# A change to a kernel

A Trainium2 kernel in Tile for eight cores. Each change is traced through the code before it is run; then its result is given, and at the end why.

## The inputs

From the reference program:

~~~python
kernel_name = 'mk_conv_seq_d2_conv_nchw256_17440b'
~~~

The reference program's inputs, by name, type and shape, before any split over the cores:

~~~text
x: bfloat16 [2, 256, 64, 64]
L0_conv_w_qkv: bfloat16 [768, 256]
L0_conv_w_proj: bfloat16 [256, 256]
L1_conv_g_w: bfloat16 [256, 256]
L1_conv_g_b: bfloat16 [256]
L1_conv_theta_w: bfloat16 [64, 64]
L1_conv_theta_b: bfloat16 [64]
L1_conv_phi_w: bfloat16 [64, 192]
L1_conv_phi_b: bfloat16 [64]
L1_conv_W_w: bfloat16 [256, 256]
L1_conv_W_b: bfloat16 [256]
L1_conv_bn_gamma: bfloat16 [256]
L1_conv_bn_beta: bfloat16 [256]
L1_conv_bn_mean: bfloat16 [256]
L1_conv_bn_var: bfloat16 [256]
~~~

## The kernel

This version passes the check below. Lines that stand in the diff are not repeated here, as marked.

~~~python
from concourse import bass, mybir
# ... lines 2 to 14 stand in the diff
    def __init__(self, tc, ins, outs):
        self.tc, self.nc, self.ins, self.out = tc, tc.nc, ins, outs[0]
    def open_pools(self, stack):
        tc = self.tc
        self.cp = stack.enter_context(tc.sbuf_pool(name="const", bufs=1))
        self.wp = stack.enter_context(tc.sbuf_pool(name="work", bufs=2))
        self.pp = stack.enter_context(tc.sbuf_pool(name="pexp", bufs=5))
        self.sp = stack.enter_context(tc.psum_pool(name="spsum", bufs=2))
        self.ap = stack.enter_context(tc.psum_pool(name="acc", bufs=1))
# ... lines 24 to 29 stand in the diff
        pid = nc.sync.partition_id()
        self.xs = [[cp.tile([128, 2, 1024], BF, name=f"x{b}_{j}") for j in range(4)] for b in range(2)]
        xv = [x[b].rearrange("(hf p) h w -> p hf (h w)", hf=2) for b in range(2)]
        def ldx(b, j, lo, hi, eng):
            eng.dma_start(out=self.xs[b][j][:, :, lo:hi], in_=xv[b][:, :, 1024 * j + lo:1024 * j + hi])
        w3 = cp.tile([96, 256], BF, name="w3")
        self.w3 = w3
        wq = ins["L0_conv_w_qkv"].rearrange("(t h r) c -> t h r c", t=3, h=8)
        ldx(0, 0, 0, 512, nc.scalar)
        for t in range(3):
# ... lines 40 to 46 stand in the diff
        nc.sync.dma_start(out=self.vt[12:13, 0:64], in_=ins["L1_conv_phi_b"].rearrange("(a p) -> a p", a=1))
        nc.sync.dma_start(out=self.vt[12:13, 64:128], in_=ins["L1_conv_theta_b"].rearrange("(a p) -> a p", a=1))
        def nat(nm):
            t = cp.tile([128, 2, 256], BF, name="n_" + nm)
            nc.sync.dma_start(out=t[:], in_=ins[nm].rearrange("(a p) c -> p a c", a=2))
            return t
        self.wp_n, self.g_n, self.W_n = nat("L0_conv_w_proj"), nat("L1_conv_g_w"), nat("L1_conv_W_w")
        self.pt_n = cp.tile([128, 256], BF, name="pt_n")
        nc.gpsimd.memset(self.pt_n[:], 0.0)
        nc.sync.dma_start(out=self.pt_n[0:64, 64:256], in_=ins["L1_conv_phi_w"][:, :])
        nc.sync.dma_start(out=self.pt_n[64:128, 0:64], in_=ins["L1_conv_theta_w"][:, :])
        for j in range(4):
            ldx(1, j, 0, 1024, nc.sync)
        self.xo = [cp.tile([128, 2, 4, 128], BF, name=f"xo{b}") for b in range(2)]
        for b in range(2):
            for hf in range(2):
                src = x[b].rearrange("(hf p) h w -> p hf (h w)", hf=2)[:, hf].rearrange("p (e r t) -> p e r t", e=4, r=8)
                nc.sync.dma_start(out=self.xo[b][:, hf, :, :], in_=src[:, :, bass.ds(pid, 1), :].rearrange("p e r t -> p e (r t)"))
    def tiles(self):
        cp, nc = self.cp, self.nc
        self.ident = cp.tile([128, 128], BF, name="ident")
        make_identity(nc, self.ident[:])
# ... lines 69 to 105 stand in the diff
        vT = T([128, 13], "vT", F32)
        self.vT = vT
        ps = self.scr([128, 16], BF)
        nc.tensor.transpose(ps[:, 0:13], self.vt[:, :], self.ident[0:13, 0:13])
        nc.vector.tensor_copy(out=vT[:], in_=ps[:, 0:13])
# ... lines 111 to 139 stand in the diff
                    nc.tensor.transpose(ps[:, ch, 128 * oh:128 * oh + 128], src[:, oh, 128 * ch:128 * ch + 128], self.ident[:])
            nc.vector.tensor_copy(out=dst[:], in_=ps[:])
            yield
        self.ptT = T([128, 2, 128], "ptT")
        ps = self.scr([128, 2, 128], BF)
        for ch in range(2):
            nc.tensor.transpose(ps[:, ch, :], self.pt_n[:, 128 * ch:128 * ch + 128], self.ident[:])
        nc.vector.tensor_copy(out=self.ptT[:], in_=ps[:])
        yield
        ps = self.scr([128, 2])
        for oh in range(2):
            for ch in range(2):
# ... lines 152 to 256 stand in the diff
        nc.vector.tensor_scalar(out=nm[:], in0=m[:], scalar1=-1.0, scalar2=None, op0=ALU.mult)
        ps = self.scr([128, 512])
# ... lines 259 to 375 stand in the diff
        for v in gen:
            yield v
def kernel(tc, ins, outs):
    from contextlib import ExitStack
    k = Kernel(tc, ins, outs)
# ... lines 381 to 392 stand in the diff
~~~

## The check

Each version is built for the chip and then run in the instruction-level simulator with its race detector on. The run must end, and the outputs must be finite and agree with the reference within bounds. A version can fail by a data race, a semaphore race, a deadlock, NaN or inf, wrong values, a read of memory that it has not written, or a refusal by the build. The simulator fills memory that was never written with NaN and refuses most reads of bytes that still belong to an earlier tile. Tile gives a tile its slot at its first write; tiles of one tag take their slots in the order in which the code first writes them, while other ready work may be reordered; a deadlock over slots is found when the kernel is built.

## Change 1, to the kernel above

~~~diff
--- before.py
+++ after.py
@@ -2,13 +2,16 @@
 from concourse.masks import make_identity
 BF = mybir.dt.bfloat16
 F32 = mybir.dt.float32
+I32 = mybir.dt.int32
+U16 = mybir.dt.uint16
 ACTF = mybir.ActivationFunctionType
 ALU = mybir.AluOpType
 AX = mybir.AxisListType
 ENG = mybir.EngineType
 GROUPS = [list(range(8))]
 SCALE = 32.0 ** -0.5
-PAYW = 324
+SAFE = 40.0
+SUPERS = [(0, 1, 2), (3, 4, 5), (6, 7)]
 def input_shard_spec():
     return {}
 class Kernel:
@@ -24,6 +27,10 @@
         self.rp = stack.enter_context(tc.psum_pool(name="scr", bufs=1))
     def scr(self, shape, dt=F32):
         return self.rp.tile(shape, dt, tag="scr", name="scr")
+    def stile(self):
+        return self.sp.tile([128, 3, 512], F32, tag="s", name="s")
+    def ptile(self):
+        return self.pp.tile([128, 3, 512], BF, tag="p", name="p")
     def loads(self):
         nc, cp, ins = self.nc, self.cp, self.ins
         x = ins["x"]
@@ -40,7 +47,7 @@
             nc.sync.dma_start(out=w3[32 * t:32 * t + 32, :], in_=wq[t, bass.ds(pid, 1), :, :].rearrange("h r c -> (h r) c"))
         ldx(0, 0, 512, 1024, nc.scalar)
         for j in range(1, 4):
-            ldx(0, j, 0, 1024, nc.sync if j % 2 else nc.scalar)
+            ldx(0, j, 0, 1024, nc.sync)
         self.vt = cp.tile([13, 128], BF, name="vt")
         for i, nm in enumerate(["g_b", "W_b", "bn_gamma", "bn_beta", "bn_mean", "bn_var"]):
             nc.sync.dma_start(out=self.vt[2 * i:2 * i + 2, :], in_=ins["L1_conv_" + nm].rearrange("(a p) -> a p", a=2))
@@ -69,37 +76,46 @@
         T = lambda shape, name, dt=BF: cp.tile(shape, dt, name=name)
         self.wq4 = T([128, 2, 128], "wq4")
         self.wk4 = T([128, 2, 128], "wk4")
+        self.wqk = T([128, 2, 64], "wqk")
         self.wv = T([128, 2, 32], "wv")
-        self.Q = [[T([128, 512], f"q{b}_{j}") for j in range(8)] for b in range(2)]
-        self.K = [[T([128, 512], f"k{b}_{j}") for j in range(8)] for b in range(2)]
-        self.V = [[T([128, 4, 64], f"v{b}_{j}") for j in range(8)] for b in range(2)]
+        self.Q = [T([128, 4096], f"q{b}") for b in range(2)]
+        self.K = [T([128, 4096], f"k{b}") for b in range(2)]
+        self.V = [T([128, 32, 33], f"v{b}") for b in range(2)]
         for b in range(2):
-            for j in range(8):
-                nc.gpsimd.memset(self.V[b][j][:, :, 32:64], 1.0)
+            nc.gpsimd.memset(self.V[b][:, :, 32:33], 1.0)
         R4 = lambda f: [[f(b, e) for e in range(4)] for b in range(2)]
-        self.att_s = {}
-        self.att_r = R4(lambda b, e: T([32, 8, 128], f"ar{b}{e}"))
-        self.pay = R4(lambda b, e: T([32, PAYW], f"pay{b}{e}"))
-        self.kvk = R4(lambda b, e: [T([128, PAYW], f"kv{b}{e}{k}") for k in range(2)])
+        self.att_s = R4(lambda b, e: T([128, 8, 32], f"as{b}{e}"))
+        self.att_r = R4(lambda b, e: T([128, 8, 32], f"ar{b}{e}"))
+        self.kvr = R4(lambda b, e: T([128, 8, 96], f"kv{b}{e}"))
+        self.kp = [T([128, 3, 32], f"kp{i}") for i in range(2)]
+        self.ones = T([128, 128], "ones")
+        nc.gpsimd.memset(self.ones[:], 1.0)
+        for i in range(2):
+            nc.gpsimd.memset(self.kp[i][64:65, 2, :], 1.0)
+        self.gwa = [[T([128, 2, 257], f"gw{b}{e}") for e in range(4)] for b in range(2)]
         for b in range(2):
             for e in range(4):
-                nc.gpsimd.memset(self.pay[b][e][:], 1.0)
+                nc.gpsimd.memset(self.gwa[b][e][:, :, 256:257], 1.0)
         self.x1 = R4(lambda b, e: T([128, 2, 128], f"x1{b}{e}"))
         self.th = [T([65, 512], f"th{b}") for b in range(2)]
-        self.phiA = [T([65, 1024], f"ph{b}") for b in range(2)]
-        self.osb = [T([128, 4, 2, 128], f"osb{b}") for b in range(2)]
-        self.fin = [T([128, 8, 1024], f"fin{b}") for b in range(2)]
+        self.osb = R4(lambda b, e: T([128, 2, 128], f"osb{b}{e}"))
+        self.fin = R4(lambda b, e: T([128, 8, 256], f"fin{b}{e}"))
         self.mx = [T([128, 4, 4], f"mx{b}", F32) for b in range(2)]
+        self.nrm = T([128, 4, 4], "nrm", F32)
+        self.attx = T([128, 32, 32], "attx")
+        nc.gpsimd.memset(self.attx[:], 0.0)
+        self.mask = T([128, 128], "mask", U16)
     def prep_qkv(self):
         nc = self.nc
+        ps = self.scr([128, 2, 96], BF)
         for hf in range(2):
-            ps = self.scr([128, 96], BF)
-            nc.tensor.transpose(ps[:, :], self.w3[:, 128 * hf:128 * hf + 128], self.ident[0:96, 0:96])
-            for w4, o in ((self.wq4, 0), (self.wk4, 32)):
-                nc.vector.tensor_copy(
-                    out=w4[:, hf, :].rearrange("p (r d) -> p r d", r=4),
-                    in_=ps[:, o:o + 32].unsqueeze(1).to_broadcast([128, 4, 32]))
-            nc.vector.tensor_copy(out=self.wv[:, hf, :], in_=ps[:, 64:96])
+            nc.tensor.transpose(ps[:, hf, :], self.w3[:, 128 * hf:128 * hf + 128], self.ident[0:96, 0:96])
+        for w4, o in ((self.wq4, 0), (self.wk4, 32)):
+            nc.vector.tensor_copy(
+                out=w4[:].rearrange("p c (r d) -> p c r d", r=4),
+                in_=ps[:, :, o:o + 32].unsqueeze(2).to_broadcast([128, 2, 4, 32]))
+        nc.vector.tensor_copy(out=self.wv[:], in_=ps[:, :, 64:96])
+        nc.vector.tensor_copy(out=self.wqk[:], in_=ps[:, :, 0:64])
     def prep_rest(self):
         nc, cp = self.nc, self.cp
         T = lambda shape, name, dt=BF: cp.tile(shape, dt, name=name)
@@ -111,29 +127,21 @@
         gb = T([128, 2], "gb16")
         nc.vector.tensor_copy(out=gb[:], in_=ps[:, 0:2])
         s = T([128, 2], "s_bn", F32)
+        half = T([128, 2], "half", F32)
+        nc.gpsimd.memset(half[:], -0.5)
         nc.vector.tensor_scalar(out=s[:], in0=vT[:, 10:12], scalar1=1e-5, scalar2=None, op0=ALU.add)
-        nc.scalar.activation(out=s[:], in_=s[:], func=ACTF.Sqrt)
-        nc.vector.reciprocal(s[:], s[:])
+        nc.gpsimd.tensor_tensor(out=s[:], in0=s[:], in1=half[:], op=ALU.pow)
+        yield
         nc.vector.tensor_tensor(out=s[:], in0=s[:], in1=vT[:, 4:6], op=ALU.mult)
         tb = T([128, 2], "tb", F32)
         self.tb = tb
         nc.vector.tensor_tensor(out=tb[:], in0=vT[:, 2:4], in1=vT[:, 8:10], op=ALU.subtract)
         nc.vector.tensor_tensor(out=tb[:], in0=tb[:], in1=s[:], op=ALU.mult)
         nc.vector.tensor_tensor(out=tb[:], in0=tb[:], in1=vT[:, 6:8], op=ALU.add)
-        yield
-        self.wpT = T([32, 8, 256], "wpT")
-        for hg in range(2):
-            ps = self.scr([32, 4, 256], BF)
-            for h in range(4):
-                for oh in range(2):
-                    c = (4 * hg + h) * 32
-                    nc.tensor.transpose(ps[:, h, 128 * oh:128 * oh + 128], self.wp_n[:, oh, c:c + 32], self.ident[:])
-            nc.vector.tensor_copy(out=self.wpT[:, 4 * hg:4 * hg + 4, :], in_=ps[:])
-            yield
         for oh in range(2):
             nc.vector.tensor_scalar(out=self.W_n[:, oh, :], in0=self.W_n[:, oh, :], scalar1=s[:, oh:oh + 1], scalar2=None, op0=ALU.mult)
-        self.gT, self.WsT = T([128, 2, 256], "gT"), T([128, 2, 256], "WsT")
-        for dst, src in ((self.gT, self.g_n), (self.WsT, self.W_n)):
+        self.wpT, self.gT, self.WsT = T([128, 2, 256], "wpT"), T([128, 2, 256], "gT"), T([128, 2, 256], "WsT")
+        for dst, src in ((self.wpT, self.wp_n), (self.gT, self.g_n), (self.WsT, self.W_n)):
             ps = self.scr([128, 2, 256], BF)
             for ch in range(2):
                 for oh in range(2):
@@ -152,105 +160,204 @@
                 nc.tensor.matmul(ps[:, oh:oh + 1], self.WsT[:, ch, 128 * oh:128 * oh + 128], gb[:, ch:ch + 1], start=ch == 0, stop=ch == 1)
         nc.vector.tensor_tensor(out=tb[:], in0=tb[:], in1=ps[:, 0:2], op=ALU.add)
         yield
+        self.gwT, self.pwT = T([128, 2, 256], "gwT"), T([128, 2, 128], "pwT")
+        for dst, w, n in ((self.gwT, self.gT, 256), (self.pwT, self.ptT, 128)):
+            ps = self.scr([128, 2, n])
+            for ch in range(2):
+                for kh in range(2):
+                    nc.tensor.matmul(ps[:, ch, :], self.wp_n[:, kh, 128 * ch:128 * ch + 128], w[:, kh, :], start=kh == 0, stop=kh == 1)
+            nc.vector.tensor_copy(out=dst[:], in_=ps[:])
+            yield
     def xslice(self, b, j, ch, lo, n):
         return self.xs[b][j // 2][:, ch, 512 * (j % 2) + lo:512 * (j % 2) + lo + n]
-    def do_q(self, b, j, w=None, dst=None):
-        nc = self.nc
-        w, dst = (w or self.wq4), (dst or self.Q)
+    def proj(self, ps, b, j, w):
+        for ch in range(2):
+            self.nc.tensor.matmul(ps, w[:, ch, :], self.xslice(b, j, ch, 0, 512), start=ch == 0, stop=ch == 1)
+    def do_direct(self, kind, b, j):
+        w, dst = (self.wq4, self.Q) if kind == "q" else (self.wk4, self.K)
         ps = self.scr([128, 512])
-        for ch in range(2):
-            nc.tensor.matmul(ps[:], w[:, ch, :], self.xslice(b, j, ch, 0, 512), start=ch == 0, stop=ch == 1)
-        nc.vector.tensor_copy(out=dst[b][j][:], in_=ps[:])
-    def do_k(self, b, j):
-        self.do_q(b, j, self.wk4, self.K)
+        self.proj(ps[:], b, j, w)
+        self.nc.vector.tensor_copy(out=dst[b][:, 512 * j:512 * j + 512], in_=ps[:])
+    def do_qk(self, b, j):
+        nc = self.nc
+        ps = self.scr([64, 512])
+        self.proj(ps[:], b, j, self.wqk)
+        st = self.wp.tile([64, 512], BF, name="stage")
+        nc.vector.tensor_copy(out=st[:], in_=ps[:])
+        for r in range(4):
+            for i, dst in enumerate((self.Q, self.K)):
+                nc.sync.dma_start(out=dst[b][32 * r:32 * r + 32, 512 * j:512 * j + 512], in_=st[32 * i:32 * i + 32, :])
     def do_v(self, b, j):
         nc = self.nc
         ps = self.scr([128, 4, 32])
         for kt in range(4):
             for ch in range(2):
                 nc.tensor.matmul(ps[:, kt, :], self.xslice(b, j, ch, 128 * kt, 128), self.wv[:, ch, :], start=ch == 0, stop=ch == 1)
-        nc.vector.tensor_copy(out=self.V[b][j][:, :, 0:32], in_=ps[:])
-    def evac(self, b, c, acc):
+        nc.vector.tensor_copy(out=self.V[b][:, 4 * j:4 * j + 4, 0:32], in_=ps[:])
+    def norms(self, b):
         nc, wp = self.nc, self.wp
-        t1 = wp.tile([64, 512], F32, name="ev1", bufs=1)
-        nc.vector.tensor_copy(out=t1[:], in_=acc[64:128, :])
-        t2 = wp.tile([64, 512], F32, name="ev2", bufs=1)
-        nc.vector.tensor_tensor(out=t2[:], in0=acc[0:64, :], in1=t1[:], op=ALU.add)
-        tr = wp.tile([32, 16, 32], F32, name="ev3", bufs=1)
-        nc.vector.transpose(tr[:].rearrange("p a b -> p (a b)"), t2[32:64, :])
-        rc = wp.tile([32, 16], F32, name="ev4")
-        nc.vector.reciprocal(rc[:], tr[:, :, 0])
-        bc = wp.tile([32, 16, 32], F32, name="ev5", bufs=1)
-        nc.vector.tensor_copy(out=bc[:], in_=rc[:].unsqueeze(2).to_broadcast([32, 16, 32]))
-        rb = wp.tile([32, 512], F32, name="ev6", bufs=1)
-        nc.vector.transpose(rb[:], bc[:].rearrange("p a b -> p (a b)"))
-        if c % 2 == 0:
-            self.att_s[b, c // 2] = wp.tile([32, 8, 128], BF, name="att_s")
-        dst = self.att_s[b, c // 2][:].rearrange("p s f -> p (s f)")[:, 512 * (c % 2):512 * (c % 2) + 512]
-        nc.vector.tensor_tensor(out=dst, in0=t2[0:32, :], in1=rb[:], op=ALU.mult)
+        for i, t in enumerate((self.Q, self.K)):
+            for q in range(4):
+                sq = wp.tile([32, 1024], BF, name="sq")
+                nc.gpsimd.tensor_tensor(out=sq[:], in0=t[b][0:32, 1024 * q:1024 * q + 1024], in1=t[b][0:32, 1024 * q:1024 * q + 1024], op=ALU.mult)
+                yield
+                ps = self.scr([128, 8])
+                for k in range(8):
+                    nc.tensor.matmul(ps[:, k:k + 1], sq[:, 128 * k:128 * k + 128], self.ones[0:32, 0:1], start=True, stop=True)
+                nc.vector.tensor_reduce(out=self.nrm[:, 2 * b + i, q:q + 1], in_=ps[:], axis=AX.X, op=ALU.max)
+                yield
+    def flag(self):
+        nc, wp = self.nc, self.wp
+        n16 = wp.tile([128, 4], F32, name="n16", bufs=1)
+        nc.vector.tensor_reduce(out=n16[:], in_=self.nrm[:], axis=AX.X, op=ALU.max)
+        nb = wp.tile([128, 4], BF, name="nb", bufs=1)
+        nc.vector.tensor_scalar(out=nb[:], in0=n16[:], scalar1=1.01, scalar2=None, op0=ALU.mult)
+        ps = self.scr([1, 4, 128], BF)
+        for i in range(4):
+            nc.tensor.transpose(ps[:, i, :], nb[:, i:i + 1], self.ident[:])
+        m = wp.tile([1, 4], F32, name="fm", bufs=1)
+        nc.vector.tensor_reduce(out=m[:], in_=ps[:], axis=AX.X, op=ALU.max)
+        yield
+        pr = wp.tile([1, 2], F32, name="fp", bufs=1)
+        mv = m[:].rearrange("p (b i) -> p b i", b=2)
+        nc.vector.tensor_tensor(out=pr[:], in0=mv[:, :, 0], in1=mv[:, :, 1], op=ALU.mult)
+        ok = wp.tile([1, 2], F32, name="fo", bufs=1)
+        nc.vector.tensor_scalar(out=ok[:], in0=pr[:], scalar1=(SAFE / SCALE) ** 2, scalar2=None, op0=ALU.is_le)
+        bad = wp.tile([1, 1], F32, name="fb", bufs=1)
+        nc.vector.tensor_tensor(out=bad[:], in0=ok[:, 0:1], in1=ok[:, 1:2], op=ALU.mult)
+        nc.vector.tensor_scalar(out=bad[:], in0=bad[:], scalar1=-1.0, scalar2=1.0, op0=ALU.mult, op1=ALU.add)
+        fi = wp.tile([1, 1], I32, name="fi", bufs=1)
+        nc.vector.tensor_copy(out=fi[:], in_=bad[:])
+        b16 = wp.tile([1, 1], BF, name="fb16", bufs=1)
+        nc.vector.tensor_copy(out=b16[:], in_=bad[:])
+        ps = self.scr([128, 1])
+        nc.tensor.matmul(ps[:], self.ones[0:1, :], b16[:], start=True, stop=True)
+        nc.vector.tensor_copy(out=self.mask[:], in_=ps[:].to_broadcast([128, 128]))
+        self.fi = fi
+        yield
+    def fallback(self):
+        nc, tc, wp = self.nc, self.tc, self.wp
+        fv = nc.values_load(self.fi[0:1, 0:1], engines=(ENG.PE, ENG.Activation, ENG.DVE), min_val=0, max_val=1)
+        with tc.If(fv > 0):
+            for b in range(2):
+                with tc.For_i(0, 32) as i:
+                    s, p = self.stile(), self.ptile()
+                    q = self.Q[b][0:32, bass.ds(i * 128, 128)]
+                    mx = wp.tile([128, 8], F32, name="fmx", bufs=1)
+                    for k in range(8):
+                        nc.tensor.matmul(s[:, 0, :], q, self.K[b][0:32, 512 * k:512 * k + 512], start=True, stop=True)
+                        nc.vector.tensor_reduce(out=mx[:, k:k + 1], in_=s[:, 0, :], axis=AX.X, op=ALU.max)
+                    nm = wp.tile([128, 1], F32, name="fnm", bufs=1)
+                    nc.vector.tensor_reduce(out=nm[:], in_=mx[:], axis=AX.X, op=ALU.max)
+                    nc.vector.tensor_scalar(out=nm[:], in0=nm[:], scalar1=-SCALE, scalar2=None, op0=ALU.mult)
+                    for k in range(8):
+                        nc.tensor.matmul(s[:, 0, :], q, self.K[b][0:32, 512 * k:512 * k + 512], start=True, stop=True)
+                        nc.scalar.activation(out=p[:, 0, :], in_=s[:, 0, :], func=ACTF.Exp, scale=SCALE, bias=nm[:])
+                        tp = self.scr([128, 4, 128], BF)
+                        for a in range(4):
+                            nc.tensor.transpose(tp[:, a, :], p[:, 0, 128 * a:128 * a + 128], self.ident[:])
+                        pt = p[:, 1, :].rearrange("p (a q) -> p a q", a=4)
+                        nc.vector.tensor_copy(out=pt, in_=tp[:])
+                        for a in range(4):
+                            nc.tensor.matmul(s[:, 1, 0:33], pt[:, a, :], self.V[b][:, 4 * k + a, :], start=k + a == 0, stop=k == 7 and a == 3)
+                    r = wp.tile([128, 1], F32, name="fr", bufs=1)
+                    nc.vector.reciprocal(r[:], s[:, 1, 32:33])
+                    nc.vector.tensor_scalar(out=self.attx[:, bass.ds(i, 1), :].rearrange("p a d -> p (a d)"), in0=s[:, 1, 0:32], scalar1=r[:], scalar2=None, op0=ALU.mult)
+                if b == 0:
+                    for e in range(4):
+                        nc.vector.tensor_copy(out=self.att_s[0][e][:], in_=self.attx[:, 8 * e:8 * e + 8, :])
+    def evac(self, b, cs, acc):
+        nc, wp = self.nc, self.wp
+        n = len(cs)
+        rc = wp.tile([128, 3, 4], F32, name="rc")
+        nc.vector.reciprocal(rc[:, 0:n, :], acc[:, 0:n, :, 32])
+        for i, c in enumerate(cs):
+            dst = self.att_s[b][c // 2][:, 4 * (c % 2):4 * (c % 2) + 4, :]
+            nc.vector.tensor_tensor(out=dst, in0=acc[:, i, :, 0:32], in1=rc[:, i, :].unsqueeze(2).to_broadcast([128, 4, 32]), op=ALU.mult)
+        if b == 1:
+            for i, c in enumerate(cs):
+                dst = self.att_s[b][c // 2][:, 4 * (c % 2):4 * (c % 2) + 4, :]
+                nc.vector.copy_predicated(dst, self.mask[:].rearrange("p (a d) -> p a d", a=4), self.attx[:, 4 * c:4 * c + 4, :])
+            for c in cs:
+                if c % 2:
+                    self.a2a(b, c // 2)
     def a2a(self, b, e):
         cc = self.cc
         sem = self.sem_a[b][e]
-        inc = cc.remote_dma_broadcast_einops(self.att_r[b][e][:], self.att_s[b, e][:], remote_sem=sem, rearrange="R p S f -> S p R f")
+        inc = cc.remote_dma_broadcast_einops(self.att_r[b][e][:], self.att_s[b][e][:], remote_sem=sem, rearrange="R p S f -> S p R f")
         cc.wait_inc(sem, inc, acquire=[self.att_r[b][e][:]])
     def post(self, b, e):
         nc, wp = self.nc, self.wp
-        ps = self.scr([128, 2, 128])
+        fast = b == 1 and e == 3
+        ps = self.scr([128, 2, 128], BF)
+        av = self.att_r[b][e][:].rearrange("p h d -> p (h d)")
+        for ch in range(2):
+            nc.tensor.transpose(ps[:, ch, :], av[:, 128 * ch:128 * ch + 128], self.ident[:])
+        aT = wp.tile([128, 2, 128], BF, name="aT")
+        nc.vector.tensor_copy(out=aT[:], in_=ps[:])
+        if not fast:
+            yield
+        x1 = self.x1[b][e]
+        xo = self.xo[b][:, :, e, :]
+        def residual():
+            ps = self.scr([128, 2, 128])
+            for oh in range(2):
+                for ch in range(2):
+                    nc.tensor.matmul(ps[:, oh, :], self.wpT[:, ch, 128 * oh:128 * oh + 128], aT[:, ch, :], start=ch == 0, stop=ch == 1)
+            nc.vector.tensor_tensor(out=x1[:], in0=ps[:], in1=xo, op=ALU.add)
+        if fast:
+            ps = self.ap.tile([128, 3, 128], F32, tag="acc", name="cv")
+            ops = [(self.gT, self.ptT, xo), (self.gwT, self.pwT, aT[:])]
+        else:
+            residual()
+            yield
+            ps = self.scr([128, 3, 128])
+            ops = [(self.gT, self.ptT, x1[:])]
+        n = len(ops)
+        for oh in range(3):
+            for k, (g, pt, src) in enumerate(ops):
+                for ch in range(2):
+                    w = g[:, ch, 128 * oh:128 * oh + 128] if oh < 2 else pt[:, ch, :]
+                    nc.tensor.matmul(ps[:, oh, :], w, src[:, ch, :], start=k + ch == 0, stop=k == n - 1 and ch == 1)
+        kp = self.kp[e % 2]
         for oh in range(2):
-            for h in range(8):
-                nc.tensor.matmul(ps[:, oh, :], self.wpT[:, h, 128 * oh:128 * oh + 128], self.att_r[b][e][:, h, :], start=h == 0, stop=h == 7)
-        x1 = self.x1[b][e]
-        nc.vector.tensor_tensor(out=x1[:], in0=ps[:], in1=self.xo[b][:, :, e, :], op=ALU.add)
-        yield
-        ps = self.scr([128, 3, 128])
-        for oh in range(2):
-            for ch in range(2):
-                nc.tensor.matmul(ps[:, oh, :], self.gT[:, ch, 128 * oh:128 * oh + 128], x1[:, ch, :], start=ch == 0, stop=ch == 1)
-        for ch in range(2):
-            nc.tensor.matmul(ps[:, 2, :], self.ptT[:, ch, :], x1[:, ch, :], start=ch == 0, stop=ch == 1)
-        gp = wp.tile([128, 2, 32], BF, name="gp")
-        for oh in range(2):
-            nc.vector.tensor_reduce(out=gp[:, oh, :], in_=ps[:, oh, :].rearrange("p (r w t) -> p w r t", r=2, t=2), axis=AX.XY, op=ALU.max)
+            nc.vector.tensor_reduce(out=kp[:, oh, :], in_=ps[:, oh, :].rearrange("p (r w t) -> p w r t", r=2, t=2), axis=AX.XY, op=ALU.max)
         phf = wp.tile([64, 32], F32, name="phf")
         nc.vector.tensor_reduce(out=phf[:], in_=ps[0:64, 2, :].rearrange("p (r w t) -> p w r t", r=2, t=2), axis=AX.XY, op=ALU.max)
-        ph = wp.tile([64, 32], BF, name="phb")
-        nc.vector.tensor_scalar(out=ph[:], in0=phf[:], scalar1=self.vT[0:64, 12:13], scalar2=None, op0=ALU.add)
+        nc.vector.tensor_scalar(out=kp[0:64, 2, :], in0=phf[:], scalar1=self.vT[0:64, 12:13], scalar2=None, op0=ALU.add)
+        cc, sem = self.cc, self.sem_k[b][e]
+        inc = cc.remote_dma_broadcast_einops(self.kvr[b][e][:], kp[:].rearrange("p a k -> p (a k)"), remote_sem=sem, repeat="R p f -> S p R f")
+        cc.wait_inc(sem, inc, acquire=[self.kvr[b][e][:]])
         nc.vector.tensor_scalar(out=self.th[b][0:64, 128 * e:128 * e + 128], in0=ps[64:128, 2, :], scalar1=self.vT[64:128, 12:13], scalar2=None, op0=ALU.add)
-        yield
-        ps = self.scr([32, 256])
-        for ch in range(2):
-            nc.tensor.matmul(ps[:], gp[:, ch, :], self.WsT[:, ch, :], start=ch == 0, stop=ch == 1)
-        pay = self.pay[b][e]
-        nc.vector.tensor_copy(out=pay[:, 0:256], in_=ps[:])
-        pst = self.scr([32, 64], BF)
-        nc.tensor.transpose(pst[:], ph[:], self.ident[0:64, 0:64])
-        nc.vector.tensor_copy(out=pay[:, 258:322], in_=pst[:])
-        cc, sem = self.cc, self.sem_k[b][e]
-        inc = 0
+        if fast:
+            residual()
+        yield
+    def phi(self, b, kt, rows):
+        return self.kvr[b][kt // 2][0:rows, 4 * (kt % 2):4 * (kt % 2) + 4, 64:96]
+    def gw(self, b, e, tail=False):
+        nc = self.nc
+        ps = self.scr([128, 2, 256])
         for k in range(2):
-            inc += cc.remote_dma_broadcast_einops(self.kvk[b][e][k][:], pay[16 * k:16 * k + 16, :], remote_sem=sem, repeat="R p f -> S (R p) f")
-        cc.wait_inc(sem, inc, acquire=[t[:] for t in self.kvk[b][e]])
-        yield
-    def keys(self, b, e):
-        nc = self.nc
-        ps = self.scr([65, 2, 128], BF)
-        for k in range(2):
-            nc.tensor.transpose(ps[:, k, :], self.kvk[b][e][k][:, 258:323], self.ident[:])
-        nc.vector.tensor_copy(out=self.phiA[b][:, 256 * e:256 * e + 256], in_=ps[:].rearrange("p a b -> p (a b)"))
-        yield
-    def l1max(self, b, e, qp):
-        nc = self.nc
-        ps = self.scr([128, 2, 256])
-        for i in range(2):
-            q = 2 * qp + i
-            nc.tensor.matmul(ps[:, i, :], self.th[b][0:64, 128 * q:128 * q + 128], self.phiA[b][0:64, 256 * e:256 * e + 256], start=True, stop=True)
-        nc.vector.tensor_reduce(out=self.mx[b][:, 2 * qp:2 * qp + 2, e], in_=ps[:], axis=AX.X, op=ALU.max)
-    def l1(self, b):
+            for ch in range(2):
+                nc.tensor.matmul(ps[:, k, :], self.kvr[b][e][:, 4 * k:4 * k + 4, 32 * ch:32 * ch + 32], self.WsT[:, ch, :], start=ch == 0, stop=ch == 1)
+        cp = nc.scalar.copy if tail else nc.vector.tensor_copy
+        cp(out=self.gwa[b][e][:, :, 0:256], in_=ps[:])
+    def l1max(self, b, e, qs, ps):
+        nc = self.nc
+        for i, q in enumerate(qs):
+            nc.tensor.matmul(ps[:, i, :], self.th[b][0:64, 128 * q:128 * q + 128], self.kvr[b][e][0:64, :, 64:96], start=True, stop=True)
+        nc.vector.tensor_reduce(out=self.mx[b][:, qs[0]:qs[0] + len(qs), e], in_=ps[:, 0:len(qs), :], axis=AX.X, op=ALU.max)
+    def maxes(self, b, e):
+        self.gw(b, e)
+        yield
+        todo = [(k, (e,)) for k in range(e)] + [(e, (0, 1)), (e, (2, 3))]
+        todo = [(k, tuple(q for q in qs if q <= e)) for k, qs in todo]
+        for k, qs in todo:
+            if qs:
+                self.l1max(b, k, qs, self.scr([128, 2, 256]))
+                yield
+    def negmax(self, b):
         nc, wp = self.nc, self.wp
-        for e in range(4):
-            for qp in range(2):
-                self.l1max(b, e, qp)
-                yield
         m = wp.tile([128, 4], F32, name="m1")
         nc.vector.tensor_reduce(out=m[:], in_=self.mx[b][:], axis=AX.X, op=ALU.max)
         nm = wp.tile([128, 4], BF, name="nm1")
@@ -259,117 +366,234 @@
         for q in range(4):
             nc.tensor.matmul(ps[64:65, 128 * q:128 * q + 128], nm[:, q:q + 1], self.ident[:], start=True, stop=True)
         nc.vector.tensor_copy(out=self.th[b][64:65, :], in_=ps[64:65, :])
+    def send_out(self, b, q):
+        cc, sem, nc = self.cc, self.sem_o[b][q], self.nc
+        fin = self.fin[b][q]
+        inc = cc.remote_dma_broadcast_einops(fin[:], self.osb[b][q][:].rearrange("p h t -> p (h t)"), remote_sem=sem, repeat="R p f -> S p R f")
+        cc.wait_inc(sem, inc, acquire=[fin[:]])
+    def store(self, b, q):
+        nc = self.nc
+        o = self.xs[b][q]
+        fv = self.fin[b][q][:].rearrange("p r (h t) -> p r h t", h=2)
+        ov = self.out[b].rearrange("(oh p) h w -> p oh (h w)", oh=2)
+        for oh in range(2):
+            nc.vector.tensor_copy(out=o[:, oh, :].rearrange("p (r t) -> p r t", r=8), in_=fv[:, :, oh, :])
+            nc.sync.dma_start(out=ov[:, oh, 1024 * q:1024 * q + 1024], in_=o[:, oh, :])
+    def l1_s(self, b, s, kts):
+        for i, kt in enumerate(kts):
+            self.nc.tensor.matmul(s[:, i, :], self.phi(b, kt, 65), self.th[b][:, :], start=True, stop=True)
+    def yav(self, b, y, pt, q, kts):
+        for kt in kts:
+            self.nc.tensor.matmul(y, pt[kt][:, 128 * q:128 * q + 128], self.gwa[b][kt // 2][:, kt % 2, :], start=kt == 0, stop=kt == 7)
+    def ynorm(self, y, act):
+        nc, wp = self.nc, self.wp
+        r = wp.tile([128, 1], F32, name="r1")
+        nc.vector.reciprocal(r[:], y[:, 256:257])
+        yn = wp.tile([128, 256], BF, name="yn")
+        if act:
+            nc.scalar.activation(out=yn[:], in_=y[:, 0:256], func=ACTF.Copy, scale=r[:])
+        else:
+            nc.vector.tensor_scalar(out=yn[:], in0=y[:, 0:256], scalar1=r[:], scalar2=None, op0=ALU.mult)
+        return yn
+    def yout(self, b, q, yn, yt):
+        nc = self.nc
+        for oh in range(2):
+            nc.tensor.transpose(yt[:, oh, :], yn[:, 128 * oh:128 * oh + 128], self.ident[:])
+        for oh in range(2):
+            nc.vector.scalar_tensor_tensor(out=self.osb[b][q][:, oh, :], in0=yt[:, oh, :], scalar=self.tb[:, oh:oh + 1], in1=self.x1[b][q][:, oh, :], op0=ALU.add, op1=ALU.add)
+        self.send_out(b, q)
+    def l1(self, b):
+        nc = self.nc
+        self.negmax(b)
         yield
         pt = []
         for lo, n in ((0, 3), (3, 3), (6, 2)):
-            s = self.sp.tile([128, 3, 512], F32, tag="s", name="s")
-            p = self.pp.tile([128, 3, 512], BF, tag="p", name="p")
-            for i in range(n):
-                nc.tensor.matmul(s[:, i, :], self.phiA[b][:, 128 * (lo + i):128 * (lo + i) + 128], self.th[b][:, :], start=True, stop=True)
+            s, p = self.stile(), self.ptile()
+            self.l1_s(b, s, range(lo, lo + n))
             nc.scalar.activation(out=p[:, 0:n, :], in_=s[:, 0:n, :], func=ACTF.Exp)
             pt += [p[:, i, :] for i in range(n)]
             yield
         for q in range(4):
             y = self.scr([128, 257])
-            for kt in range(8):
-                nc.tensor.matmul(y[:], pt[kt][:, 128 * q:128 * q + 128], self.kvk[b][kt // 2][kt % 2][:, 0:257], start=kt == 0, stop=kt == 7)
-            r = wp.tile([128, 1], F32, name="r1")
-            nc.vector.reciprocal(r[:], y[:, 256:257])
-            yn = wp.tile([128, 256], BF, name="yn")
-            nc.vector.tensor_scalar(out=yn[:], in0=y[:, 0:256], scalar1=r[:], scalar2=None, op0=ALU.mult)
-            yield
-            yt = self.scr([128, 2, 128], BF)
-            for oh in range(2):
-                nc.tensor.transpose(yt[:, oh, :], yn[:, 128 * oh:128 * oh + 128], self.ident[:])
-            for oh in range(2):
-                nc.vector.scalar_tensor_tensor(out=self.osb[b][:, q, oh, :], in0=yt[:, oh, :], scalar=self.tb[:, oh:oh + 1], in1=self.x1[b][q][:, oh, :], op0=ALU.add, op1=ALU.add)
-            yield
-        cc, sem = self.cc, self.sem_o[b]
-        src = self.osb[b][:].rearrange("p e h t -> p (e h t)")
-        inc = cc.remote_dma_broadcast_einops(self.fin[b][:], src, remote_sem=sem, repeat="R p f -> S p R f")
-        cc.wait_inc(sem, inc, acquire=[self.fin[b][:]])
-        yield
-        fv = self.fin[b][:].rearrange("p r (e h t) -> p r e h t", e=4, h=2)
-        ov = self.out[b].rearrange("(oh p) h w -> p oh (h w)", oh=2)
-        for oh in range(2):
-            for e in range(4):
-                nc.sync.dma_start(out=ov[:, oh, 1024 * e:1024 * e + 1024].rearrange("p (r t) -> p r t", r=8), in_=fv[:, :, e, oh, :])
-        yield
+            self.yav(b, y[:], pt, q, range(4))
+            yield
+            self.yav(b, y[:], pt, q, range(4, 8))
+            yn = self.ynorm(y, False)
+            yield
+            self.yout(b, q, yn, self.scr([128, 2, 128], BF))
+            yield
+        for q in range(4):
+            self.store(b, q)
+            yield
+    def l1_tail(self, b):
+        nc = self.nc
+        self.negmax(b)
+        sa, sb = self.stile(), self.stile()
+        pa, pb, pc = self.ptile(), self.ptile(), self.ptile()
+        self.l1_s(b, sa, range(0, 3))
+        nc.scalar.activation(out=pa[:], in_=sa[:], func=ACTF.Exp)
+        self.l1_s(b, sb, range(3, 6))
+        nc.scalar.activation(out=pb[:], in_=sb[:], func=ACTF.Exp)
+        sc = [self.ap.tile([128, 1, 512], F32, tag="acc", name="sc"), self.scr([128, 1, 512])]
+        for i in range(2):
+            self.l1_s(b, sc[i], [6 + i])
+            nc.scalar.activation(out=pc[:, i, :], in_=sc[i][:, 0, :], func=ACTF.Exp)
+        pt = [pa[:, i, :] for i in range(3)] + [pb[:, i, :] for i in range(3)] + [pc[:, i, :] for i in range(2)]
+        ya, yb = self.stile(), self.stile()
+        y = [ya[:, i, 0:257] for i in range(3)] + [yb[:, 0, 0:257]]
+        for q in range(3):
+            self.yav(b, y[q], pt, q, range(0, 3))
+        for q in range(3):
+            self.yav(b, y[q], pt, q, range(3, 6))
+        self.yav(b, y[3], pt, 3, range(0, 6))
+        for q in range(4):
+            self.yav(b, y[q], pt, q, range(6, 8))
+            yn = self.ynorm(y[q], True)
+            yt = self.scr([128, 2, 128], BF) if q % 2 else self.ap.tile([128, 2, 128], BF, tag="acc", name="yt")
+            self.yout(b, q, yn, yt)
+        for q in range(4):
+            self.store(b, q)
+    def order(self):
+        items = []
+        for b in range(2):
+            for cs in SUPERS:
+                for j in range(8):
+                    if b == 0 and cs[0] == 0 and j == 0:
+                        items += [(b, cs, c, kt) for c in cs for kt in range(4)]
+                    else:
+                        items += [(b, cs, c, 4 * j + kt) for kt in range(4) for c in cs]
+        return items
     def run(self):
         nc, tc = self.nc, self.tc
         self.prep_qkv()
-        items = [(b, c, t) for b in range(2) for c in range(8) for t in range(32)]
+        items = self.order()
         groups = [items[i:i + 3] for i in range(0, len(items), 3)]
         done = set()
         def need(kind, b, j):
-            if (kind, b, j) not in done:
+            if (kind, b, j) in done:
+                return False
+            if kind == "v":
+                self.do_v(b, j)
                 done.add((kind, b, j))
-                {"q": self.do_q, "k": self.do_k, "v": self.do_v}[kind](b, j)
-        def bg_qkv(b, q0):
+            elif b == 0 and j < 3:
+                self.do_direct(kind, b, j)
+                done.add((kind, b, j))
+            else:
+                self.do_qk(b, j)
+                done.update({("q", b, j), ("k", b, j)})
+            return True
+        s = self.stile()
+        for i, w in enumerate((self.wq4, self.wk4)):
+            self.proj(s[:, i, :], 0, 0, w)
+        nc.vector.tensor_copy(out=self.Q[0][:, 0:512], in_=s[:, 0, :])
+        nc.scalar.copy(out=self.K[0][:, 0:512], in_=s[:, 1, :])
+        done.update({("q", 0, 0), ("k", 0, 0)})
+        def first():
+            for kind, j in [("q", 1), ("q", 2), ("v", 0), ("k", 1), ("v", 1), ("k", 2), ("v", 2)]:
+                if need(kind, 0, j):
+                    yield
+            for j in range(3, 8):
+                for kind in "kv":
+                    if need(kind, 0, j):
+                        yield
+        def second():
+            yield from self.prep_rest()
             for j in range(8):
                 for kind in "kv":
-                    if (kind, b, j) not in done:
-                        need(kind, b, j)
+                    if need(kind, 1, j):
                         yield
-            for j in range(q0, 8):
-                if ("q", b, j) not in done:
-                    need("q", b, j)
-                    yield
-        def chain():
-            yield from self.at(0, bg_qkv(0, 1))
-            yield from self.at(6, self.prep_rest())
-            yield from self.at(30, bg_qkv(1, 0))
+            yield from self.norms(0)
+            yield from self.norms(1)
+            yield from self.flag()
+        def third():
+            yield from self.at(90, iter(()))
             for e in range(4):
-                yield from self.at(96 + 4 * e, self.post(0, e))
+                yield from self.post(0, e)
+                yield
             for e in range(4):
-                yield from self.at(122 + e, self.keys(0, e))
-            yield from self.at(128, self.l1(0))
-        def chain1():
-            for e in range(4):
-                yield from self.at((8 + 2 * e + 2) * 32 // 3 + 8, self.post(1, e))
-            for e in range(4):
-                yield from self.at(0, self.keys(1, e))
-            yield from self.at(0, self.l1(1))
+                yield from self.maxes(0, e)
+            yield from self.l1(0)
+        def fourth(e):
+            yield from self.post(1, e)
+            yield
+            yield from self.maxes(1, e)
         self.g = 0
-        bg, bg1 = chain(), chain1()
+        A, B = first(), second()
+        C = third()
+        D = [fourth(e) for e in range(3)]
+        ready = {}
         pq = []
         accs = {}
         def av(p, its):
-            for i, (b, c, t) in enumerate(its):
+            for i, (b, cs, c, t) in enumerate(its):
                 need("v", b, t // 4)
-                if t == 0:
-                    accs[b, c] = self.ap.tile([128, 512], F32, tag="acc", name="acc")
-                h = 64 * (t % 2)
-                acc = accs[b, c]
-                nc.tensor.matmul(acc[h:h + 64, :], self.V[b][t // 4][:, t % 4, :], p[:, i, :], start=t < 2, stop=t >= 30, tile_position=(0, h))
-                if t == 31:
-                    self.evac(b, c, acc)
-                    if c % 2:
-                        self.a2a(b, c // 2)
+                new = (b, cs) not in accs
+                if new:
+                    accs[b, cs] = [self.ap.tile([128, 3, 4, 33], F32, tag="acc", name="acc"), 0]
+                acc, cnt = accs[b, cs]
+                accs[b, cs][1] = cnt + 1
+                last = cnt + 1 == 32 * len(cs)
+                for k in range(4):
+                    nc.tensor.matmul(
+                        acc[:, cs.index(c), k, :], p[:, i, 128 * k:128 * k + 128], self.V[b][:, t, :],
+                        start=new and k == 0, stop=last and k == 3, skip_group_check=True)
+                if last:
+                    self.evac(b, cs, acc)
+                    for c2 in cs:
+                        if c2 % 2:
+                            ready[b, c2 // 2] = self.g
+                    if b == 0 and cs == SUPERS[-1]:
+                        for _ in B:
+                            pass
+                        self.fallback()
+                        for e in range(4):
+                            self.a2a(0, e)
         for g, its in enumerate(groups):
             self.g = g
-            s = self.sp.tile([128, 3, 512], F32, tag="s", name="s")
-            for i, (b, c, t) in enumerate(its):
+            for (b, cs, c, t) in its:
                 need("q", b, c)
                 need("k", b, t // 4)
+            s = self.stile()
+            for i, (b, cs, c, t) in enumerate(its):
                 r = 32 * ((3 * g + i) % 4)
-                nc.tensor.matmul(s[:, i, :], self.K[b][t // 4][r:r + 32, 128 * (t % 4):128 * (t % 4) + 128], self.Q[b][c][r:r + 32, :], start=True, stop=True, tile_position=(r, 0))
-            p = self.pp.tile([128, 3, 512], BF, tag="p", name="p")
+                nc.tensor.matmul(s[:, i, :], self.K[b][r:r + 32, 128 * t:128 * t + 128], self.Q[b][r:r + 32, 512 * c:512 * c + 512], start=True, stop=True, tile_position=(r, 0))
+            p = self.ptile()
             n = len(its)
             nc.scalar.activation(out=p[:, 0:n, :], in_=s[:, 0:n, :], func=ACTF.Exp, scale=SCALE)
             pq.append((p, its))
             if len(pq) > 2:
                 av(*pq.pop(0))
-            if g > 4 or g % 2:
-                if next(bg, "end") == "end":
-                    next(bg1, None)
+            if g < 6 or g % 2 == 0:
+                order = (A, B)
+            else:
+                order = (B, A)
+            for gen in order:
+                if next(gen, "end") != "end":
+                    break
+            else:
+                if next(C, "end") == "end":
+                    for e in range(3):
+                        if (1, e) in ready and g >= ready[1, e] + 3 and next(D[e], "end") != "end":
+                            break
         while pq:
             av(*pq.pop(0))
         self.g = 10 ** 6
-        for _ in bg:
+        for gen in [C] + D:
+            for _ in gen:
+                pass
+        for _ in self.post(1, 3):
             pass
-        for _ in bg1:
-            pass
+        b, e = 1, 3
+        t = self.stile()
+        tv = t[:].rearrange("p a (h k) -> p a h k", h=2)
+        for k in range(3):
+            self.l1max(b, k, (3,), tv[:, k])
+        t = self.stile()
+        tv = t[:].rearrange("p a (h k) -> p a h k", h=2)
+        self.l1max(b, e, (0, 1), tv[:, 0])
+        self.l1max(b, e, (2, 3), tv[:, 1])
+        self.gw(b, e, True)
+        self.l1_tail(b)
     def at(self, g0, gen):
         while self.g < g0:
             yield "wait"
@@ -381,12 +605,12 @@
     with ExitStack() as stack:
         k.open_pools(stack)
         k.tiles()
-        recv = [t[:] for bt in k.att_r for t in bt] + [t[:] for bt in k.kvk for et in bt for t in et] + [t[:] for t in k.fin]
-        with tc.collective(replica_groups=GROUPS, shared_outs=recv, sems=18) as cc:
+        recv = [t[:] for bt in k.att_r for t in bt] + [t[:] for bt in k.kvr for t in bt] + [t[:] for bt in k.fin for t in bt]
+        with tc.collective(replica_groups=GROUPS, shared_outs=recv, sems=24) as cc:
             k.cc = cc
             k.sem_a = [[cc.sems[4 * b + e] for e in range(4)] for b in range(2)]
             k.sem_k = [[cc.sems[8 + 4 * b + e] for e in range(4)] for b in range(2)]
-            k.sem_o = [cc.sems[16 + b] for b in range(2)]
+            k.sem_o = [[cc.sems[16 + 4 * b + e] for e in range(4)] for b in range(2)]
             k.loads()
             with tc.manual_schedule(engines={ENG.PE, ENG.Activation, ENG.DVE}):
                 k.run()
~~~

### Trace

1. Hunks in order.
- Header: adds `I32`, `U16`, `SAFE`, `SUPERS`; drops `PAYW`. Adds helpers `stile` (3 PSUM banks, tag s) and `ptile` (tag p).
- `loads`: all x[0] pieces from j=1 go on the sync queue.
- `tiles`: Q, K and V become one tile per b; `att_s` becomes constant; `kvr`, `kp`, `ones`, `gwa`, `nrm`, `attx`, `mask` are new; `fin` and `osb` are split per e.
- `prep_qkv`: one scr tile for both halves, plus `wqk`.
- `prep_rest`: GpSimd `pow` replaces the Sqrt; `wpT` changes layout; `gwT` and `pwT` are new.
- Projections: `do_direct` and `do_qk` with stage DMAs. `norms`, `flag` and `fallback` are new.
- `evac`, `post`, `l1` and `run` are rewritten; `gw`, `maxes`, `l1_tail` and `order` are new.
- Collective: 24 semaphores.

2. PSUM space. Tag s takes 2 × 3 banks, acc one bank, scr one bank: eight. The largest scr tiles, `[128, 2, 256]` and `[128, 512]` F32, are 2048 B. `[128, 3, 4, 33]` is 1584 B. Each fits its bank.

3. SBUF. The large items are xs 32 KiB, fin 32, Q and K 32, pexp 15, kvr 12, gwa 8 and V, att, x1, osb, xo about 4 each. With weights and work tiles this stays near 180 KiB, against about 208 usable.

4. Do twelve interleaved accumulators in one bank destroy each other? `start=new and k == 0` is set once per (b, cs). The Trainium skill's PSUM page states that `first_mm` clears the bits of the whole bank on the quadrants written, and that a later matmul overwrites where the bit is clear. The first matmul writes columns 0..32 on all 128 partitions; the remaining eleven 33-column pieces find clear bits, overwrite, then add. This is the page's first idiom, with disjoint columns. The count `32 * len(cs)` gives 96, 96, 64, so `last` fires once per super.

5. Middle trip across the batch border: 256 items make group 85 hold item 255 (b=0, last) and items 256, 257 (b=1). Its `av` runs at g=87. Item 255 emits evac, drains B, emits fallback and the four a2a calls; item 256 then takes the acc slot after evac's reads. `third` waits until g=90, so post(0, 0) follows a2a(0, 0).

6. Are Q and K complete where read? For b=0, j<3 `do_direct` writes q and k; for j≥3 and b=1 `do_qk` writes both and marks both. The stage rows 0:32 go to Q and 32:64 to K, four replicas each. `norms` for b=1 follows all eight j in `second`. `need` precedes each score matmul. Every byte has a writer.

7. Is a scr tile held over a yield while another generator takes scr? `l1` holds `y` between its two `yav` calls. A and B are ended by then, D advances only after C ends, and the main loop itself uses no scr there. All other uses finish before their yield.

8. Slots of tag p: `l1` holds three, and `pq` holds p(g-2) and p(g-1) when p(g) is first written. That makes six for five slots. ACT waits for p(g-2); PE issues scores(g), then av(g-2), neither of which needs exp(g). The release arrives, so no cycle forms. In fallback p(85), p(86), p(87) plus one for each b make five. In `l1_tail` only three live.

9. Attention shapes: lhsT p is keys × 128 queries and rhs V is keys × 33, so acc is queries × 33 with the sum in column 32, where V holds 1.0. `att_s` is token, S, d; the exchange gives token, head, d. The transpose of `av` yields channels h·32+d, matching `wp_n` columns and the new `wpT`.

10. Fast post: `gwT` is the sum over k of `wp_n[k,c]` times `gT[k,o]`, so g(xo)+gw(aT) equals g(x1). The cv tile uses acc after the last evac. Each oh group finishes before the next start, so cleared bits do no harm.

11. Are all 16 entries of `mx` written? `maxes(e)` covers (q=e, k<e) and (q≤e, k=e). For b=1, e=0..2 come from D; the end code adds k=0..2 with q=3 and e=3 with q=0..3. Complete.

12. `kp` is `[128, 3, 32]`. Planes 0 and 1 are written on 128 partitions, plane 2 on 0:64 by the tensor_scalar and on 64:65 by the memset. Partitions 65..127 of plane 2 have no writer, yet `kp[:].rearrange("p a k -> p (a k)")` sends them. Where do the NaN bytes go? Into `kvr[65:128, :, 64:96]`. Readers: `phi` takes rows 0:65, `l1max` rows 0:64, `gw` columns 0:64. No compute instruction touches them. No earlier tile owned the const bytes. What remains is whether a plain copy of unwritten bytes is itself refused; the printed check leaves that partly open.

13. `kp[e % 2]` is reused two posts later. The rewrite by DVE is ordered behind the send by Tile's tile tracking; `att_s` slots were recycled the same way. Receivers use a separate `kvr` per (b, e), so no remote overwrite exists.

14. Flag and fallback: `nb` columns transpose to `[1, 128]` bf16, four even-length runs. `attx` is zeroed, so `copy_predicated` has written data under mask 0. In fallback, scores use bank 0 and the output accumulates in bank 1 of s. For b=0 `attx` is copied out before b=1 overwrites it. Loads of the flag name only PE, Activation and DVE, the engines that work inside. The Trainium skill does not say whether GpSimd `tensor_tensor` takes `pow`.

15. Tail: `sa`, `sb`, `ya`, `yb` take slots in order after their exps; y[0..2] and y[3] lie in four different banks, so interleaved groups are independent. `yt` alternates acc and scr, each released by the preceding reads. `ynorm` with Copy needs a `[128,1]` scale, which is legal.

16. Row tiles: the three scores of a group use different r but banks i=0,1,2, so within a group different row tiles never share a bank.

17. Semaphores: a uses 0..7, k 8..15, o 16..23; each has one kind of increment and one wait. `store` reuses `xs` after all projections, tracked as a write after reads.

18. Weighing: the only real blemish is the unwritten block of `kp`, which a copy moves and nothing computes on. If a copy of such bytes is refused, the version stops there with an unwritten read. The riskiest new access is that send; the lines closing it for values are the row limits in `phi` and `l1max`. The forecast is a pass, with that read as the main alternative.

Verdict before the run: it passes the check (chance of passing: 64 in 100).

### Result

The version was refused by the build.

~~~text
AssertionError: matmul: the stationary operand (lhsT) lowers to [[768, 128], [96, 4], [1, 32]], which must be a [K, M] pattern with exactly one free dimension (got 3 dims including the partition dim); slice or rearrange lhsT so its free dims merge (the compiler back end: "RHS AP can only have one free dimension")
~~~

## Trying a fix

The message rejects a stationary operand `[[768, 128], [96, 4], [1, 32]]`: 128 partitions, then four runs of 32 elements, 96 apart. A `kvr` row is 8 × 96 = 768 elements, and `gw` passes `[:, 4 * k:4 * k + 4, 32 * ch:32 * ch + 32]` as `lhsT`. Each core's 96 elements hold two value planes and one phi plane, so the 32 keys of adjacent cores never meet and the free dims cannot merge. The new `kvr` layout set this off. `phi` has the same slip with columns 64:96, used as `lhsT` by `l1_s`. A repair can lay the 256 keys of each plane side by side. One local copy per (b, e) into a packed tile serves `gw`, `phi` and `l1max`, and leaves the exchange's einops pattern alone. That copy reads plane 2 on every partition, so the rows 65..127 of step 12 need a writer too.

~~~diff
--- before.py
+++ after.py
@@ -88,9 +88,10 @@
         self.att_r = R4(lambda b, e: T([128, 8, 32], f"ar{b}{e}"))
         self.kvr = R4(lambda b, e: T([128, 8, 96], f"kv{b}{e}"))
+        self.kvt = R4(lambda b, e: T([128, 3, 256], f"kvt{b}{e}"))
         self.kp = [T([128, 3, 32], f"kp{i}") for i in range(2)]
         self.ones = T([128, 128], "ones")
         nc.gpsimd.memset(self.ones[:], 1.0)
         for i in range(2):
-            nc.gpsimd.memset(self.kp[i][64:65, 2, :], 1.0)
+            nc.gpsimd.memset(self.kp[i][64:128, 2, :], 1.0)
         self.gwa = [[T([128, 2, 257], f"gw{b}{e}") for e in range(4)] for b in range(2)]
         for b in range(2):
@@ -333,6 +334,10 @@
             residual()
         yield
+    def pack(self, b, e):
+        self.nc.vector.tensor_copy(
+            out=self.kvt[b][e][:].rearrange("p a (r k) -> p a r k", r=8),
+            in_=self.kvr[b][e][:].rearrange("p r (a k) -> p a r k", a=3))
     def phi(self, b, kt, rows):
-        return self.kvr[b][kt // 2][0:rows, 4 * (kt % 2):4 * (kt % 2) + 4, 64:96]
+        return self.kvt[b][kt // 2][0:rows, 2, 128 * (kt % 2):128 * (kt % 2) + 128]
     def gw(self, b, e, tail=False):
         nc = self.nc
@@ -340,5 +345,5 @@
         for k in range(2):
             for ch in range(2):
-                nc.tensor.matmul(ps[:, k, :], self.kvr[b][e][:, 4 * k:4 * k + 4, 32 * ch:32 * ch + 32], self.WsT[:, ch, :], start=ch == 0, stop=ch == 1)
+                nc.tensor.matmul(ps[:, k, :], self.kvt[b][e][:, ch, 128 * k:128 * k + 128], self.WsT[:, ch, :], start=ch == 0, stop=ch == 1)
         cp = nc.scalar.copy if tail else nc.vector.tensor_copy
         cp(out=self.gwa[b][e][:, :, 0:256], in_=ps[:])
@@ -346,7 +351,8 @@
         nc = self.nc
         for i, q in enumerate(qs):
-            nc.tensor.matmul(ps[:, i, :], self.th[b][0:64, 128 * q:128 * q + 128], self.kvr[b][e][0:64, :, 64:96], start=True, stop=True)
+            nc.tensor.matmul(ps[:, i, :], self.th[b][0:64, 128 * q:128 * q + 128], self.kvt[b][e][0:64, 2, :], start=True, stop=True)
         nc.vector.tensor_reduce(out=self.mx[b][:, qs[0]:qs[0] + len(qs), e], in_=ps[:, 0:len(qs), :], axis=AX.X, op=ALU.max)
     def maxes(self, b, e):
+        self.pack(b, e)
         self.gw(b, e)
         yield
@@ -591,4 +597,5 @@
         t = self.stile()
         tv = t[:].rearrange("p a (h k) -> p a h k", h=2)
+        self.pack(b, e)
         self.l1max(b, e, (0, 1), tv[:, 0])
         self.l1max(b, e, (2, 3), tv[:, 1])
~~~

Every former matmul read of `kvr` now takes one contiguous run of 128 or 256 elements, in the old key order, and each `pack` precedes its readers in program order. The eight packed tiles add 12 KiB per partition, to about 192 of 208 KiB. The copy waits for the same exchange that `gw` waited for. The main risk is a fault that the refusal hid: `pow` on GpSimd, the fallback's dynamic slices, or a race. Chance of passing: 57 in 100.

The patched version was refused by the build.

~~~text
ValueError: tc.If if_I-2489: instruction I-9053 in arm block tile_context_88_test_kernel_if_I-2489_true executes on engine Pool, but the condition value is only available on Activation, DVE, PE — engines without the condition value skip the If's arms entirely, so this work would never execute and anything synchronizing with it would deadlock at the join. Make the condition value available on Pool (e.g. values_load(..., engines=...) or alloc_registers(..., engines=...) that include it), or move this work out of the If.
~~~

### A second try, on top of the first

The first fault is gone: the build no longer rejects a stationary operand, and a second refusal that it hid now shows. An instruction, I-9053, in the true arm of `tc.If(fv > 0)` runs on Pool, while the condition value exists on Activation, DVE and PE alone. The arm writes no GpSimd call; its compute is matmul, vector and scalar work. It does hold `tc.For_i(0, 32)`, whose back edge by default drains, meets in an all-engine barrier and resets semaphores per engine. I-9053 is therefore likely the loop's Pool part. The line at fault is `engines=(ENG.PE, ENG.Activation, ENG.DVE)` in `fallback`. The barrier also takes in the sync engine, so adding Pool alone would likely leave the same slip there. The value has to reach all five engines, and the loops must stay in the arm.

~~~diff
--- before.py
+++ after.py
@@ -239,5 +239,5 @@
     def fallback(self):
         nc, tc, wp = self.nc, self.tc, self.wp
-        fv = nc.values_load(self.fi[0:1, 0:1], engines=(ENG.PE, ENG.Activation, ENG.DVE), min_val=0, max_val=1)
+        fv = nc.values_load(self.fi[0:1, 0:1], engines=(ENG.PE, ENG.Activation, ENG.DVE, ENG.Pool, ENG.SP), min_val=0, max_val=1)
         with tc.If(fv > 0):
             for b in range(2):
~~~

With the flag loaded on all five engines, each takes the same branch, so every participant of the loop barriers enters or skips the arm together. No memory is added; two more engines read `fi` and wait for it. The first exchange follows the join, so no send is caught inside. Still open are the loop's dynamic slices, `pow` on GpSimd, and races or slot orders that the two refusals hid. Chance of passing: 60 in 100.

The patched version passed the check.

The run confirms that the version as patched passes: packed stationary operands, the flag on five engines. It was not run on a chip. The patch cures both faults for the check. The second message shows that Pool needs the value while its instruction stays in the arm. That sync needs it too is not proven, nor is the need for the wider memset, since no run tested either alone. The patch costs a DVE copy per (b, e), 12 KiB per partition, and the freedom of Pool and sync from waiting for `fi`. Nothing printed shows whether the run took the arm of `tc.If`, so the pass may say nothing of the values that the fallback computes.

## Why change 1 failed

Two rules decide the case, and both come from the build's messages. A stationary operand may have one free dimension, so its free dims must merge. Every engine that executes an instruction in an arm of `tc.If` must hold the condition value, since an engine without it skips the arms.

Before the change, `self.kvk[b][e][k][:, 258:323]` was one contiguous slice, and the matmuls took `phiA` and `WsT` slices with one free dimension each. The refused `lhsT` was the one in `gw`: `maxes` calls `gw` before `l1` reaches `l1_s`.

For the second fault, `fallback` itself is new, and with it the `tc.If` around `tc.For_i(0, 32)`. The engines that its written lines name are not all that the arm uses: a loop's back edge by default is a barrier over all engines with a semaphore reset on each. The run bears out that loading the value on all five is enough; it does not name the refused instruction's kind.

On a chip. The build refuses this version, so no program exists and nothing reaches a chip.

The trace in hindsight. Step 12 says nothing false, but it missed the first fault. It listed the readers of `kvr` and asked only whether they touch unwritten bytes, never whether `4 * k:4 * k + 4, 32 * ch:32 * ch + 32` is a legal `lhsT`. Step 9 checked the shapes of the attention matmuls; no step checked the operands of `gw`.

Step 14 is false where it calls PE, Activation and DVE "the engines that work inside": the second message places an instruction of the arm on Pool. It counted the written calls and left out what `tc.For_i` adds. It also left open whether GpSimd `tensor_tensor` takes `pow`; the patched version passed with that line in it.

Step 18 is false where it calls the unwritten block of `kp` "the only real blemish". That concern is real in the code: `kp[i][64:65, 2, :]` leaves partitions 65 to 127 of plane 2 unwritten, and the send copies them. The patched version fills `64:128`. Whether the send would have been refused was not run.

Step 6 is wrong in one detail that does not bear on either refusal: for b=0, j=0 `run` itself writes Q and K and marks both done, so `do_direct` serves only j=1 and j=2.

To carry over. When a buffer's layout changes and its slices feed matmuls directly, write out the [step, count] pairs of each stationary operand and check that the free dims merge into one. When a `tc.For_i` loop stands inside a `tc.If`, count the engines of its back edge among those that need the condition value.
